# A change to a kernel

A Trainium2 kernel in Tile. Each change is traced through the code before it is run; then its result is given, and at the end why.

## The inputs

From the reference program:

~~~python
kernel_name = 'mk_sandwich_d1_jaxref_r4_4ece8e'
~~~

The reference program's inputs, by name, type and shape:

~~~text
L0_attn_x: float32 [16, 512, 256]
L0_attn_in_proj_w: float32 [1288, 256]
L0_attn_conv_w: float32 [768, 4]
L0_attn_conv_b: float32 [768]
L0_attn_dt_bias: float32 [8]
L0_attn_A_log: float32 [8]
L0_attn_D: float32 [8]
L0_attn_norm_w: float32 [512]
L0_attn_out_proj_w: float32 [256, 512]
L0_ffn_W1: float32 [1024, 256]
L0_ffn_b1: float32 [1024]
L0_ffn_W2: float32 [256, 1024]
L0_ffn_b2: float32 [256]
~~~

## The kernel

This version passes the check below.

~~~python
from contextlib import ExitStack
import concourse.bass as bass
import concourse.tile as tile
from concourse import mybir
from concourse.masks import make_identity
from concourse._compat import with_exitstack
F32 = mybir.dt.float32
AF = mybir.ActivationFunctionType
ALU = mybir.AluOpType
AX = mybir.AxisListType
PSUM = bass.MemoryType.PSUM
P = 128
L = 512
NC = L // P
DM = 256
DI = 512
NST = 128
NH = 8
HD = 64
CONV = DI + 2 * NST
NCV = CONV // P
DPROJ = 2 * DI + 2 * NST + NH
FF = 1024
NF = FF // P
EPS = 1e-5
ATANH = [1.0 / k for k in (17, 15, 13, 11, 9, 7, 5, 3)]
@with_exitstack
def mamba_ffn_kernel(
    ctx: ExitStack,
    tc: tile.TileContext,
    x: bass.AP,
    w_in: bass.AP,
    conv_w: bass.AP,
    conv_b: bass.AP,
    dt_bias: bass.AP,
    a_log: bass.AP,
    d_skip: bass.AP,
    norm_w: bass.AP,
    w_out: bass.AP,
    w1: bass.AP,
    b1: bass.AP,
    w2: bass.AP,
    b2: bass.AP,
    out: bass.AP,
):
    nc = tc.nc
    NB = x.shape[0]
    const = ctx.enter_context(tc.tile_pool(name="const", bufs=1))
    io = ctx.enter_context(tc.tile_pool(name="io", bufs=4))
    sa = ctx.enter_context(tc.tile_pool(name="sa", bufs=2))
    three = ctx.enter_context(tc.tile_pool(name="three", bufs=3))
    one = ctx.enter_context(tc.tile_pool(name="one", bufs=1))
    big = ctx.enter_context(tc.tile_pool(name="big", bufs=4))
    sb = ctx.enter_context(tc.tile_pool(name="sb", bufs=2))
    small = ctx.enter_context(tc.tile_pool(name="small", bufs=3))
    ps_a = ctx.enter_context(tc.tile_pool(name="ps_a", bufs=2, space=PSUM))
    ps_tr = ctx.enter_context(tc.tile_pool(name="ps_tr", bufs=2, space=PSUM))
    ps_y = ctx.enter_context(tc.tile_pool(name="ps_y", bufs=2, space=PSUM))
    ps_c = ctx.enter_context(tc.tile_pool(name="ps_c", bufs=2, space=PSUM))
    xin = {}
    def load_x(b):
        xt = io.tile([P, NC, DM], F32, tag="xin", name=f"xin_{b}")
        nc.sync.dma_start(xt, x[b].rearrange("(c p) d -> p c d", p=P))
        xin[b] = xt
    load_x(0)
    ident = const.tile([P, P], F32)
    make_identity(nc, ident)
    ones = const.tile([P, P], F32)
    nc.gpsimd.memset(ones, 1.0)
    incl = const.tile([P, P], F32)
    nc.gpsimd.affine_select(
        out=incl, in_=ones, compare_op=ALU.is_ge, fill=0.0, base=0,
        pattern=[[1, P]], channel_multiplier=-1,
    )
    after = const.tile([P, P], F32)
    nc.gpsimd.affine_select(
        out=after, in_=ones, compare_op=ALU.is_gt, fill=0.0, base=0,
        pattern=[[-1, P]], channel_multiplier=1,
    )
    mhalf = const.tile([P, NC], F32)
    nc.gpsimd.memset(mhalf, -0.5)
    win_sb = const.tile([P, 2, DPROJ], F32)
    win_v = w_in.rearrange("(k p) n -> p k n", p=P)
    nc.sync.dma_start(win_sb[:, :, DI : DI + CONV], win_v[:, :, DI : DI + CONV])
    cw_sb = const.tile([P, NCV, 4], F32)
    nc.scalar.dma_start(cw_sb, conv_w)
    cb_sb = const.tile([P, NCV], F32)
    nc.scalar.dma_start(cb_sb, conv_b)
    nc.sync.dma_start(win_sb[:, :, 0:DI], win_v[:, :, 0:DI])
    nc.sync.dma_start(win_sb[:, :, DI + CONV :], win_v[:, :, DI + CONV :])
    dtb = const.tile([P, NH], F32)
    nc.scalar.dma_start(dtb, dt_bias.partition_broadcast(P))
    alog = const.tile([P, NH], F32)
    nc.scalar.dma_start(alog, a_log.partition_broadcast(P))
    dsk = const.tile([P, NH], F32)
    nc.scalar.dma_start(dsk, d_skip.partition_broadcast(P))
    nw_sb = const.tile([P, DI // P], F32)
    nc.scalar.dma_start(nw_sb, norm_w)
    b1_sb = const.tile([P, NF], F32)
    nc.scalar.dma_start(b1_sb, b1)
    b2_sb = const.tile([P, DM], F32)
    nc.scalar.dma_start(b2_sb, b2.partition_broadcast(P))
    wo_sb = const.tile([P, DI // P, DM], F32)
    nc.sync.dma_start(wo_sb, w_out.rearrange("(k p) n -> p k n", p=P))
    w1_sb = const.tile([P, 2, FF], F32)
    nc.sync.dma_start(w1_sb, w1.rearrange("(k p) n -> p k n", p=P))
    w2_sb = const.tile([P, NF, DM], F32)
    nc.sync.dma_start(w2_sb, w2.rearrange("(k p) n -> p k n", p=P))
    negA = const.tile([P, NH], F32)
    nc.scalar.activation(negA, alog, AF.Exp)
    nc.vector.tensor_scalar_mul(negA, negA, -1.0)
    def fold_norm():
        for k in range(DI // P):
            nc.vector.tensor_scalar_mul(wo_sb[:, k, :], wo_sb[:, k, :], nw_sb[:, k : k + 1])
    def ternary(w, n):
        part = small.tile([P, 1], F32, tag="tpart", name=f"tpart_{n}")
        nc.vector.tensor_reduce(part, w, AX.XY, ALU.add, apply_absolute_value=True)
        tot = ps_tr.tile([P, 512], F32, tag="tr", name=f"ttot_{n}")
        nc.tensor.matmul(tot[:, 0:1], ones, part, start=True, stop=True)
        half = small.tile([P, 1], F32, tag="thalf", name=f"thalf_{n}")
        nc.vector.tensor_scalar(half, tot[:, 0:1], 1.0 / (DM * FF), 1e-8, ALU.mult, ALU.max)
        nc.vector.tensor_scalar_mul(half, half, 0.5)
        nhalf = small.tile([P, 1], F32, tag="tnhalf", name=f"tnhalf_{n}")
        nc.vector.tensor_scalar_mul(nhalf, half, -1.0)
        flat = w.rearrange("p k n -> p (k n)")
        for q in range(2):
            wq = flat[:, q * 1024 : (q + 1) * 1024]
            low = one.tile([P, 1024], F32, tag="r", name=f"tlow_{n}_{q}")
            nc.vector.tensor_scalar(low, wq, nhalf, None, ALU.is_lt)
            nc.vector.scalar_tensor_tensor(low, wq, half, low, ALU.is_gt, ALU.subtract)
            nc.vector.tensor_sub(low, low, wq)
            nc.vector.tensor_add(wq, wq, low)
    def row_stats(src, name):
        st = small.tile([P, NC, 6], F32, tag="st", name=f"st_{name}")
        mv = small.tile([P, NC, 2], F32, tag="mv", name=f"mv_{name}")
        for c in range(NC):
            nc.vector.bn_stats(st[:, c, :], src[:, c, :])
            nc.vector.bn_aggr(mv[:, c, :], st[:, c, :])
        rs = small.tile([P, NC], F32, tag="rs", name=f"rs_{name}")
        nc.vector.tensor_scalar_add(rs, mv[:, :, 1], EPS)
        nc.gpsimd.tensor_tensor(rs, rs, mhalf, ALU.pow)
        return mv, rs
    def normalized(dst, src, name):
        mv, rs = row_stats(src, name)
        for c in range(NC):
            nc.vector.tensor_scalar(
                dst[:, c, :], src[:, c, :], mv[:, c, 0:1], rs[:, c : c + 1],
                ALU.subtract, ALU.mult,
            )
    def transposed(dst, src, name):
        for k in range(2):
            pt = ps_tr.tile([P, 512], F32, tag="tr", name=f"pt_{name}_{k}")
            for c in range(NC):
                nc.tensor.transpose(
                    pt[:, c * P : (c + 1) * P], src[:, c, k * P : (k + 1) * P], ident
                )
            nc.scalar.copy(dst[:, k, :], pt)
    def heads(t):
        return t.rearrange("p (h d) -> p h d", h=NH)
    def stage_a(b):
        if b + 1 < NB:
            load_x(b + 1)
        x1 = three.tile([P, NC, DM], F32, tag="x1", name=f"x1_{b}")
        normalized(x1, xin[b], f"a{b}")
        x1T = one.tile([P, 2, L], F32, tag="x1T", name=f"x1T_{b}")
        transposed(x1T, x1, f"a{b}")
        yield 0.9
        pdt = ps_tr.tile([P, 512], F32, tag="tr", name=f"pdt_{b}")
        for c in range(NC):
            for k in range(2):
                nc.tensor.matmul(
                    pdt[:, c * NH : (c + 1) * NH],
                    x1T[:, k, c * P : (c + 1) * P],
                    win_sb[:, k, DI + CONV :],
                    start=(k == 0), stop=(k == 1),
                )
        dt = sa.tile([P, NC, NH], F32, tag="dt", name=f"dt_{b}")
        nc.vector.tensor_tensor(
            dt, pdt[:, 0 : NC * NH].rearrange("p (c h) -> p c h", c=NC),
            dtb.unsqueeze(1).to_broadcast([P, NC, NH]), ALU.add,
        )
        yield 1.7
        xbc = sa.tile([P, NCV, L], F32, tag="xbc", name=f"xbc_{b}")
        zs = three.tile([P, NC, DI], F32, tag="zs", name=f"zs_{b}")
        seqs[b] = dict(x1=x1, dt=dt, xbc=xbc, zs=zs)
        for m in range(NCV):
            pm = ps_a.tile([P, L], F32, tag="a", name=f"pm_{b}_{m}")
            for k in range(2):
                nc.tensor.matmul(
                    pm, win_sb[:, k, DI + m * P : DI + (m + 1) * P], x1T[:, k, :],
                    start=(k == 0), stop=(k == 1),
                )
            cv = sb.tile([P, L], F32, tag="cv", name=f"cv_{b}_{m}", bufs=3)
            nc.scalar.activation(cv, pm, AF.Copy, scale=cw_sb[:, m, 3:4])
            for j in range(1, 4):
                nc.vector.scalar_tensor_tensor(
                    cv[:, j:], pm[:, 0 : L - j], cw_sb[:, m, 3 - j : 4 - j], cv[:, j:],
                    ALU.mult, ALU.add,
                )
            yield 1.7
            if m < NC:
                pz = ps_a.tile([P, L], F32, tag="a", name=f"pz_{b}_{m}")
                for k in range(2):
                    nc.tensor.matmul(
                        pz, x1T[:, k, m * P : (m + 1) * P], win_sb[:, k, 0:DI],
                        start=(k == 0), stop=(k == 1),
                    )
                nc.scalar.activation(zs[:, m, :], pz, AF.Silu)
            nc.scalar.activation(xbc[:, m, :], cv, AF.Silu, bias=cb_sb[:, m : m + 1])
            if m < NC:
                yield 1.7
    def stage_b1(b):
        dt = seqs[b]["dt"]
        e = small.tile([P, NC, NH], F32, tag="sp_e", name=f"sp_e_{b}")
        nc.vector.scalar_tensor_tensor(e, dt, -1.0, dt, ALU.mult, ALU.max)
        nc.scalar.activation(e, e, AF.Exp, scale=-1.0)
        z = small.tile([P, NC, NH], F32, tag="sp_z", name=f"sp_z_{b}")
        nc.vector.tensor_scalar_add(z, e, 2.0)
        nc.vector.reciprocal(z, z)
        nc.vector.tensor_mul(z, z, e)
        nc.vector.tensor_mul(e, z, z)
        acc = small.tile([P, NC, NH], F32, tag="sp_a", name=f"sp_a_{b}")
        nc.vector.tensor_scalar_mul(acc, e, ATANH[0])
        for k in ATANH[1:]:
            nc.vector.scalar_tensor_tensor(acc, acc, k, e, ALU.add, ALU.mult)
        nc.vector.scalar_tensor_tensor(acc, acc, 1.0, z, ALU.add, ALU.mult)
        nc.vector.tensor_scalar_max(dt, dt, 0.0)
        nc.vector.scalar_tensor_tensor(dt, acc, 2.0, dt, ALU.mult, ALU.add)
        a = small.tile([P, NC, NH], F32, tag="a", name=f"a_{b}")
        nc.vector.tensor_tensor(a, dt, negA.unsqueeze(1).to_broadcast([P, NC, NH]), ALU.mult)
        pd = ps_tr.tile([P, 512], F32, tag="tr", name=f"pd_{b}")
        W = NC * NH
        af = a.rearrange("p c h -> p (c h)")
        for i, tri in enumerate((incl, after, ones)):
            nc.tensor.matmul(pd[:, i * W : (i + 1) * W], tri, af, start=True, stop=True)
        dec = small.tile([P, 3, NC, NH], F32, tag="dec", name=f"dec_{b}")
        nc.scalar.activation(dec.rearrange("p i c h -> p (i c h)"), pd[:, 0 : 3 * W], AF.Exp)
        yield 0.5
        mts = []
        for c in range(NC):
            n = f"{b}_{c}"
            r = one.tile([P, NH, P], F32, tag="r", name=f"r_{n}")
            nc.gpsimd.tensor_tensor(
                r, incl.unsqueeze(1).to_broadcast([P, NH, P]),
                a[:, c, :].unsqueeze(2).to_broadcast([P, NH, P]), ALU.mult,
            )
            mt = big.tile([P, NH, P], F32, tag="mt", name=f"mt_{n}")
            for q in range(2):
                hs = slice(4 * q, 4 * q + 4)
                pe = ps_a.tile([P, 512], F32, tag="a", name=f"pe_{n}_{q}")
                nc.tensor.matmul(
                    pe, after, r[:, hs, :].rearrange("p h t -> p (h t)"), start=True, stop=True
                )
                nc.scalar.activation(mt[:, hs, :].rearrange("p h t -> p (h t)"), pe, AF.Exp)
                yield 0.85
            mts.append(mt)
        seqs[b].update(dec=dec, mts=mts)
    def stage_b2(b):
        s = seqs[b]
        dt, xbc, zs, dec, mts = s["dt"], s["xbc"], s["zs"], s["dec"], s["mts"]
        def over_d(t):
            return t.unsqueeze(2).to_broadcast([P, NH, HD])
        ss = small.tile([P, NC], F32, tag="ss", name=f"ss_{b}")
        def prepare(c):
            n = f"{b}_{c}"
            tok = slice(c * P, (c + 1) * P)
            px = ps_tr.tile([P, 512], F32, tag="tr", name=f"px_{n}")
            for m in range(4):
                nc.tensor.transpose(px[:, m * P : (m + 1) * P], xbc[:, m, tok], ident)
            xdt = sb.tile([P, DI], F32, tag="xdt", name=f"xdt_{n}")
            nc.vector.tensor_tensor(heads(xdt), heads(px), over_d(dt[:, c, :]), ALU.mult)
            xd = sb.tile([P, DI], F32, tag="xd", name=f"xd_{n}")
            nc.vector.tensor_tensor(heads(xd), heads(px), over_d(dsk), ALU.mult)
            pg = ps_tr.tile([P, 512], F32, tag="tr", name=f"pg_{n}")
            nc.tensor.matmul(pg[:, 0:P], xbc[:, 4, tok], xbc[:, 5, tok], start=True, stop=True)
            nc.tensor.transpose(pg[:, P : 2 * P], xbc[:, 4, tok], ident)
            cbt = sb.tile([P, P], F32, tag="cbt", name=f"cbt_{n}")
            nc.vector.tensor_tensor(cbt, pg[:, 0:P], incl, ALU.mult)
            bT = xend = None
            if c < NC - 1:
                bT = sb.tile([P, P], F32, tag="bT", name=f"bT_{n}")
                nc.vector.tensor_copy(bT, pg[:, P : 2 * P])
                xend = sb.tile([P, DI], F32, tag="xend", name=f"xend_{n}")
                nc.gpsimd.tensor_tensor(
                    heads(xend), heads(xdt), over_d(dec[:, 1, c, :]), ALU.mult
                )
            nc.vector.tensor_tensor(
                mts[c], mts[c], cbt.unsqueeze(1).to_broadcast([P, NH, P]), ALU.mult
            )
            return xdt, xd, bT, xend
        state = None
        ready = prepare(0)
        yield 0.8
        for c in range(NC):
            n = f"{b}_{c}"
            tok = slice(c * P, (c + 1) * P)
            xdt, xd, bT, xend = ready
            if c < NC - 1:
                pst = ps_y.tile([P, DI], F32, tag="y", name=f"pst_{n}")
                nc.tensor.matmul(pst, bT, xend, start=True, stop=True)
                nstate = sb.tile([P, DI], F32, tag="state", name=f"state_{n}")
                if c == 0:
                    nc.vector.tensor_copy(nstate, pst)
                else:
                    nc.gpsimd.tensor_tensor(
                        heads(nstate), heads(state), over_d(dec[:, 2, c, :]), ALU.mult
                    )
                    nc.vector.tensor_tensor(nstate, pst, nstate, ALU.add)
                yield 0.9
                ready = prepare(c + 1)
                yield 0.8
            py = ps_y.tile([P, DI], F32, tag="y", name=f"py_{n}")
            for h in range(NH):
                nc.tensor.matmul(
                    py[:, h * HD : (h + 1) * HD], mts[c][:, h, :], xdt[:, h * HD : (h + 1) * HD],
                    start=True, stop=True,
                )
            y = sb.tile([P, DI], F32, tag="yt", name=f"y_{n}")
            nc.vector.tensor_tensor(y, py, xd, ALU.add)
            yield 1.7
            if c > 0:
                pi = ps_y.tile([P, DI], F32, tag="y", name=f"pi_{n}")
                nc.tensor.matmul(pi, xbc[:, 5, tok], state, start=True, stop=True)
                yi = one.tile([P, DI], F32, tag="yi", name=f"yi_{n}")
                nc.vector.tensor_tensor(heads(yi), heads(pi), over_d(dec[:, 0, c, :]), ALU.mult)
                nc.vector.tensor_tensor(y, y, yi, ALU.add)
            nc.gpsimd.tensor_tensor(zs[:, c, :], y, zs[:, c, :], ALU.mult)
            sq = one.tile([P, DI], F32, tag="sq", name=f"sq_{n}")
            nc.scalar.activation(sq, zs[:, c, :], AF.Square, accum_out=ss[:, c : c + 1])
            if c < NC - 1:
                state = nstate
            if c > 0:
                yield 0.9
        rms = small.tile([P, NC], F32, tag="rms", name=f"rms_{b}")
        nc.vector.tensor_scalar(rms, ss, 1.0 / DI, EPS, ALU.mult, ALU.add)
        nc.gpsimd.tensor_tensor(rms, rms, mhalf, ALU.pow)
        s["rms"] = rms
    def stage_c1(b):
        s = seqs[b]
        g, rms, x1 = s["zs"], s["rms"], s["x1"]
        att = one.tile([P, NC, DM], F32, tag="att", name=f"att_{b}")
        for c in range(NC):
            pt = ps_tr.tile([P, 512], F32, tag="tr", name=f"pgt_{b}_{c}")
            for k in range(4):
                nc.tensor.transpose(
                    pt[:, k * P : (k + 1) * P], g[:, c, k * P : (k + 1) * P], ident
                )
            gT = sb.tile([P, 4, P], F32, tag="gT", name=f"gT_{b}_{c}")
            nc.scalar.copy(gT.rearrange("p k t -> p (k t)"), pt)
            yield 0.5
            po = ps_c.tile([P, L], F32, tag="c", name=f"po_{b}_{c}")
            for k in range(4):
                nc.tensor.matmul(
                    po[:, 0:DM], gT[:, k, :], wo_sb[:, k, :], start=(k == 0), stop=(k == 3)
                )
            nc.vector.scalar_tensor_tensor(
                att[:, c, :], po[:, 0:DM], rms[:, c : c + 1], x1[:, c, :], ALU.mult, ALU.add
            )
            yield 1.7
        x2 = one.tile([P, NC, DM], F32, tag="x2", name=f"x2_{b}")
        normalized(x2, att, f"c{b}")
        nc.vector.tensor_tensor(x2, x2, xin[b], ALU.add)
        yield 3.0
        x3 = one.tile([P, NC, DM], F32, tag="att", name=f"x3_{b}")
        normalized(x3, x2, f"f{b}")
        yield 3.0
        x3T = one.tile([P, 2, L], F32, tag="x3T", name=f"x3T_{b}")
        transposed(x3T, x3, f"f{b}")
        s.update(x2=x2, x3T=x3T)
        yield 0.9
    def stage_c2(b):
        s = seqs.pop(b)
        x2, x3T = s["x2"], s["x3T"]
        hT = one.tile([P, NF, L], F32, tag="hT", name=f"hT_{b}")
        for f in range(NF):
            ph = ps_c.tile([P, L], F32, tag="c", name=f"ph_{b}_{f}")
            for k in range(2):
                nc.tensor.matmul(
                    ph, w1_sb[:, k, f * P : (f + 1) * P], x3T[:, k, :],
                    start=(k == 0), stop=(k == 1),
                )
            nc.scalar.activation(hT[:, f, :], ph, AF.Gelu, bias=b1_sb[:, f : f + 1])
            yield 1.7
        o = one.tile([P, NC, DM], F32, tag="o", name=f"o_{b}")
        for c in range(NC):
            pf = ps_c.tile([P, L], F32, tag="c", name=f"pf_{b}_{c}")
            for f in range(NF):
                nc.tensor.matmul(
                    pf[:, 0:DM], hT[:, f, c * P : (c + 1) * P], w2_sb[:, f, :],
                    start=(f == 0), stop=(f == NF - 1),
                )
                if f == NF // 2 - 1:
                    yield 1.7
            nc.vector.tensor_tensor(o[:, c, :], pf[:, 0:DM], b2_sb, ALU.add)
            yield 1.7
        normalized(o, o, f"o{b}")
        nc.gpsimd.tensor_tensor(o, o, x2, ALU.add)
        nc.sync.dma_start(out[b].rearrange("(c p) d -> p c d", p=P), o)
        yield 0.1
    def chain(*stages):
        for st in stages:
            yield from st
    def interleave(*streams):
        live = [[g, w, lo, hi, 0.0] for g, w, lo, hi in streams]
        while live:
            at = [lo + (hi - lo) * done / w for _, w, lo, hi, done in live]
            i = at.index(min(at))
            step = next(live[i][0], None)
            if step is None:
                live.pop(i)
            else:
                live[i][4] += step
    seqs = {}
    A_WORK, B1_WORK, B2_WORK, C1_WORK, C2_WORK = 19.6, 7.3, 15.5, 15.7, 27.3
    with tc.manual_schedule(engines={mybir.EngineType.Activation}):
        interleave((stage_a(0), A_WORK, 0.0, 1.0))
        fold_norm()
        ternary(w1_sb, 1)
        ternary(w2_sb, 2)
        for i in range(NB + 1):
            first, second = [], []
            head = []
            work = 0.0
            if i < NB:
                head.append(stage_b1(i))
                work += B1_WORK
            if i + 1 < NB:
                head.append(stage_a(i + 1))
                work += A_WORK
            if head:
                first.append((chain(*head), work, 0.0, 1.0))
            if i > 0:
                first.append((stage_c1(i - 1), C1_WORK, 0.0, 0.7))
                second.append((stage_c2(i - 1), C2_WORK, 0.0, 1.0))
            if i < NB:
                second.append((stage_b2(i), B2_WORK, 0.0, 0.9))
            interleave(*first)
            interleave(*second)
def kernel(
    L0_attn_x, L0_attn_in_proj_w, L0_attn_conv_w, L0_attn_conv_b, L0_attn_dt_bias, L0_attn_A_log,
    L0_attn_D, L0_attn_norm_w, L0_attn_out_proj_w, L0_ffn_W1, L0_ffn_b1, L0_ffn_W2, L0_ffn_b2,
):
    import numpy as np
    import concourse.bacc as bacc
    from concourse.bass_utils import run_bass_kernel_spmd
    def columns(v):
        return np.asarray(v).reshape(-1, P).T
    laid_out = {
        "x": L0_attn_x,
        "w_in": np.asarray(L0_attn_in_proj_w).T,
        "conv_w": np.asarray(L0_attn_conv_w).reshape(NCV, P, 4).transpose(1, 0, 2),
        "conv_b": columns(L0_attn_conv_b),
        "dt_bias": L0_attn_dt_bias,
        "a_log": L0_attn_A_log,
        "d_skip": L0_attn_D,
        "norm_w": columns(L0_attn_norm_w),
        "w_out": np.asarray(L0_attn_out_proj_w).T,
        "w1": np.asarray(L0_ffn_W1).T,
        "b1": columns(L0_ffn_b1),
        "w2": np.asarray(L0_ffn_W2).T,
        "b2": L0_ffn_b2,
    }
    nc = bacc.Bacc("TRN2", target_bir_lowering=False, num_devices=1)
    arrays, args = {}, []
    for name, v in laid_out.items():
        v = np.ascontiguousarray(v)
        arrays[f"in_{name}"] = v
        args.append(
            nc.dram_tensor(f"in_{name}", v.shape, mybir.dt.from_np(v.dtype), kind="ExternalInput").ap()
        )
    shape = arrays["in_x"].shape
    args.append(nc.dram_tensor("out_0", shape, F32, kind="ExternalOutput").ap())
    with tile.TileContext(nc) as tc:
        mamba_ffn_kernel(tc, *args)
    r = run_bass_kernel_spmd(nc, [arrays], core_ids=[0])
    return r.results[0]["out_0"]
~~~

## The check

Each version is built for the chip and then run in the instruction-level simulator with its race detector on. The run must end, and the outputs must be finite and agree with the reference within bounds. A version can fail by a data race, a semaphore race, a deadlock, NaN or inf, wrong values, a read of memory that it has not written, or a refusal by the build. The simulator fills memory that was never written with NaN and refuses most reads of bytes that still belong to an earlier tile. Tile gives a tile its slot at its first write; tiles of one tag take their slots in the order in which the code first writes them, while other ready work may be reordered; a deadlock over slots is found when the kernel is built.

## Change 1, to the kernel above

~~~diff
--- before.py
+++ after.py
@@ -5,6 +5,7 @@
 from concourse.masks import make_identity
 from concourse._compat import with_exitstack
 F32 = mybir.dt.float32
+BF16 = mybir.dt.bfloat16
 AF = mybir.ActivationFunctionType
 ALU = mybir.AluOpType
 AX = mybir.AxisListType
@@ -46,13 +47,14 @@
     nc = tc.nc
     NB = x.shape[0]
     const = ctx.enter_context(tc.tile_pool(name="const", bufs=1))
-    io = ctx.enter_context(tc.tile_pool(name="io", bufs=4))
+    io = ctx.enter_context(tc.tile_pool(name="io", bufs=3))
     sa = ctx.enter_context(tc.tile_pool(name="sa", bufs=2))
     three = ctx.enter_context(tc.tile_pool(name="three", bufs=3))
     one = ctx.enter_context(tc.tile_pool(name="one", bufs=1))
     big = ctx.enter_context(tc.tile_pool(name="big", bufs=4))
     sb = ctx.enter_context(tc.tile_pool(name="sb", bufs=2))
     small = ctx.enter_context(tc.tile_pool(name="small", bufs=3))
+    dram = ctx.enter_context(tc.tile_pool(name="dram", bufs=2, space=bass.MemoryType.DRAM))
     ps_a = ctx.enter_context(tc.tile_pool(name="ps_a", bufs=2, space=PSUM))
     ps_tr = ctx.enter_context(tc.tile_pool(name="ps_tr", bufs=2, space=PSUM))
     ps_y = ctx.enter_context(tc.tile_pool(name="ps_y", bufs=2, space=PSUM))
@@ -62,7 +64,8 @@
         xt = io.tile([P, NC, DM], F32, tag="xin", name=f"xin_{b}")
         nc.sync.dma_start(xt, x[b].rearrange("(c p) d -> p c d", p=P))
         xin[b] = xt
-    load_x(0)
+    for b in range(min(3, NB)):
+        load_x(b)
     ident = const.tile([P, P], F32)
     make_identity(nc, ident)
     ones = const.tile([P, P], F32)
@@ -77,6 +80,28 @@
         out=after, in_=ones, compare_op=ALU.is_gt, fill=0.0, base=0,
         pattern=[[-1, P]], channel_multiplier=1,
     )
+    euler = const.tile([P, NC * NH], F32)
+    nc.gpsimd.memset(euler, 2.718281828459045)
+    rhs_e = const.tile([P, NC, NH, P], BF16)
+    nc.vector.memset(rhs_e.rearrange("p c h t -> p (c h t)"), 0.0)
+    for j in range(3):
+        for c in range(NC):
+            nc.gpsimd.affine_select(
+                out=rhs_e[:, c], in_=rhs_e[:, c], compare_op=ALU.not_equal, fill=-1.0, base=-j,
+                pattern=[[-3, NH], [0, P]], channel_multiplier=1,
+            )
+    lhs_e = const.tile([P, NC, P], BF16)
+    nc.vector.memset(lhs_e, 0.0)
+    nc.vector.memset(lhs_e[0:27], 1.0)
+    never = const.tile([P, P], BF16)
+    nc.vector.memset(never, 0.0)
+    nc.gpsimd.affine_select(
+        out=never, in_=never, compare_op=ALU.is_ge, fill=-1e30, base=0,
+        pattern=[[-1, P]], channel_multiplier=1,
+    )
+    eyes = const.tile([P, 4, P], BF16)
+    for h in range(4):
+        nc.vector.tensor_copy(eyes[:, h, :], ident)
     mhalf = const.tile([P, NC], F32)
     nc.gpsimd.memset(mhalf, -0.5)
     win_sb = const.tile([P, 2, DPROJ], F32)
@@ -123,9 +148,10 @@
         nhalf = small.tile([P, 1], F32, tag="tnhalf", name=f"tnhalf_{n}")
         nc.vector.tensor_scalar_mul(nhalf, half, -1.0)
         flat = w.rearrange("p k n -> p (k n)")
+        work = one.tile([P, NF, L], F32, tag="hT", name=f"tlow_{n}")
         for q in range(2):
             wq = flat[:, q * 1024 : (q + 1) * 1024]
-            low = one.tile([P, 1024], F32, tag="r", name=f"tlow_{n}_{q}")
+            low = work[:, 2 * q : 2 * q + 2, :].rearrange("p f t -> p (f t)")
             nc.vector.tensor_scalar(low, wq, nhalf, None, ALU.is_lt)
             nc.vector.scalar_tensor_tensor(low, wq, half, low, ALU.is_gt, ALU.subtract)
             nc.vector.tensor_sub(low, low, wq)
@@ -158,8 +184,6 @@
     def heads(t):
         return t.rearrange("p (h d) -> p h d", h=NH)
     def stage_a(b):
-        if b + 1 < NB:
-            load_x(b + 1)
         x1 = three.tile([P, NC, DM], F32, tag="x1", name=f"x1_{b}")
         normalized(x1, xin[b], f"a{b}")
         x1T = one.tile([P, 2, L], F32, tag="x1T", name=f"x1T_{b}")
@@ -180,10 +204,31 @@
             dtb.unsqueeze(1).to_broadcast([P, NC, NH]), ALU.add,
         )
         yield 1.7
+        W = NC * NH
+        df = dt.rearrange("p c h -> p (c h)")
+        e = small.tile([P, W], F32, tag="sp_e", name=f"sp_e_{b}")
+        nc.vector.scalar_tensor_tensor(e, df, -1.0, df, ALU.mult, ALU.min)
+        nc.gpsimd.tensor_tensor(e, euler, e, ALU.pow)
+        z = small.tile([P, W], F32, tag="sp_z", name=f"sp_z_{b}")
+        nc.vector.tensor_scalar_add(z, e, 2.0)
+        nc.vector.reciprocal(z, z)
+        nc.vector.tensor_mul(z, z, e)
+        nc.vector.tensor_mul(e, z, z)
+        acc = small.tile([P, W], F32, tag="sp_a", name=f"sp_a_{b}")
+        nc.vector.tensor_scalar_mul(acc, e, ATANH[0])
+        for k in ATANH[1:]:
+            nc.vector.scalar_tensor_tensor(acc, acc, k, e, ALU.add, ALU.mult)
+        nc.vector.scalar_tensor_tensor(acc, acc, 1.0, z, ALU.add, ALU.mult)
+        nc.vector.tensor_scalar_max(df, df, 0.0)
+        nc.vector.scalar_tensor_tensor(df, acc, 2.0, df, ALU.mult, ALU.add)
+        a = small.tile([P, NC, NH], F32, tag="a", name=f"a_{b}")
+        nc.vector.tensor_tensor(a, dt, negA.unsqueeze(1).to_broadcast([P, NC, NH]), ALU.mult)
         xbc = sa.tile([P, NCV, L], F32, tag="xbc", name=f"xbc_{b}")
         zs = three.tile([P, NC, DI], F32, tag="zs", name=f"zs_{b}")
         seqs[b] = dict(x1=x1, dt=dt, xbc=xbc, zs=zs)
         for m in range(NCV):
+            if m == 4:
+                sums_of(b, a)
             pm = ps_a.tile([P, L], F32, tag="a", name=f"pm_{b}_{m}")
             for k in range(2):
                 nc.tensor.matmul(
@@ -209,52 +254,56 @@
             nc.scalar.activation(xbc[:, m, :], cv, AF.Silu, bias=cb_sb[:, m : m + 1])
             if m < NC:
                 yield 1.7
-    def stage_b1(b):
-        dt = seqs[b]["dt"]
-        e = small.tile([P, NC, NH], F32, tag="sp_e", name=f"sp_e_{b}")
-        nc.vector.scalar_tensor_tensor(e, dt, -1.0, dt, ALU.mult, ALU.max)
-        nc.scalar.activation(e, e, AF.Exp, scale=-1.0)
-        z = small.tile([P, NC, NH], F32, tag="sp_z", name=f"sp_z_{b}")
-        nc.vector.tensor_scalar_add(z, e, 2.0)
-        nc.vector.reciprocal(z, z)
-        nc.vector.tensor_mul(z, z, e)
-        nc.vector.tensor_mul(e, z, z)
-        acc = small.tile([P, NC, NH], F32, tag="sp_a", name=f"sp_a_{b}")
-        nc.vector.tensor_scalar_mul(acc, e, ATANH[0])
-        for k in ATANH[1:]:
-            nc.vector.scalar_tensor_tensor(acc, acc, k, e, ALU.add, ALU.mult)
-        nc.vector.scalar_tensor_tensor(acc, acc, 1.0, z, ALU.add, ALU.mult)
-        nc.vector.tensor_scalar_max(dt, dt, 0.0)
-        nc.vector.scalar_tensor_tensor(dt, acc, 2.0, dt, ALU.mult, ALU.add)
-        a = small.tile([P, NC, NH], F32, tag="a", name=f"a_{b}")
-        nc.vector.tensor_tensor(a, dt, negA.unsqueeze(1).to_broadcast([P, NC, NH]), ALU.mult)
-        pd = ps_tr.tile([P, 512], F32, tag="tr", name=f"pd_{b}")
+    def sums_of(b, a):
         W = NC * NH
         af = a.rearrange("p c h -> p (c h)")
+        pd = ps_tr.tile([P, 512], F32, tag="tr", name=f"pd_{b}")
         for i, tri in enumerate((incl, after, ones)):
             nc.tensor.matmul(pd[:, i * W : (i + 1) * W], tri, af, start=True, stop=True)
+        nc.tensor.matmul(pd[0:W, 3 * W : 3 * W + P], af, incl, start=True, stop=True)
+        sums = small.tile([P, 3, W], F32, tag="sums", name=f"sums_{b}")
+        nc.vector.tensor_copy(sums.rearrange("p i w -> p (i w)"), pd[:, 0 : 3 * W])
+        cum = pd[0:W, 3 * W : 3 * W + P]
+        cp = small.tile([W, 3, P], BF16, tag="cp", name=f"cp_{b}", bufs=1)
+        rest = small.tile([W, P], F32, tag="cr", name=f"cr_{b}", bufs=1)
+        nc.vector.tensor_copy(cp[:, 0, :], cum)
+        nc.vector.tensor_sub(rest, cum, cp[:, 0, :])
+        nc.vector.tensor_copy(cp[:, 1, :], rest)
+        nc.vector.tensor_sub(cp[:, 2, :], rest, cp[:, 1, :])
+        away = dram.tile([NC, NH, 3, P], BF16, tag="away", name=f"away_{b}")
+        nc.sync.dma_start(away.rearrange("c h j t -> (c h) j t"), cp)
+        nc.sync.dma_start(
+            lhs_e[0:24], away.rearrange("c h j t -> (h j) c t")
+        )
+        nc.sync.dma_start(
+            rhs_e[24:27].rearrange("j c h t -> j (c h) t"),
+            away.rearrange("c h j t -> j (c h) t"),
+        )
+        seqs[b]["sums"] = sums
+    def stage_b1(b):
+        s = seqs[b]
         dec = small.tile([P, 3, NC, NH], F32, tag="dec", name=f"dec_{b}")
-        nc.scalar.activation(dec.rearrange("p i c h -> p (i c h)"), pd[:, 0 : 3 * W], AF.Exp)
-        yield 0.5
+        nc.scalar.activation(
+            dec.rearrange("p i c h -> p (i c h)"), s["sums"].rearrange("p i w -> p (i w)"), AF.Exp
+        )
         mts = []
         for c in range(NC):
             n = f"{b}_{c}"
-            r = one.tile([P, NH, P], F32, tag="r", name=f"r_{n}")
-            nc.gpsimd.tensor_tensor(
-                r, incl.unsqueeze(1).to_broadcast([P, NH, P]),
-                a[:, c, :].unsqueeze(2).to_broadcast([P, NH, P]), ALU.mult,
-            )
             mt = big.tile([P, NH, P], F32, tag="mt", name=f"mt_{n}")
             for q in range(2):
                 hs = slice(4 * q, 4 * q + 4)
                 pe = ps_a.tile([P, 512], F32, tag="a", name=f"pe_{n}_{q}")
                 nc.tensor.matmul(
-                    pe, after, r[:, hs, :].rearrange("p h t -> p (h t)"), start=True, stop=True
+                    pe, lhs_e[:, c, :], rhs_e[:, c, hs, :].rearrange("p h t -> p (h t)"),
+                    start=True, stop=False,
+                )
+                nc.tensor.matmul(
+                    pe, never, eyes.rearrange("p h t -> p (h t)"), start=False, stop=True
                 )
                 nc.scalar.activation(mt[:, hs, :].rearrange("p h t -> p (h t)"), pe, AF.Exp)
-                yield 0.85
+                yield 0.45
             mts.append(mt)
-        seqs[b].update(dec=dec, mts=mts)
+        s.update(dec=dec, mts=mts)
     def stage_b2(b):
         s = seqs[b]
         dt, xbc, zs, dec, mts = s["dt"], s["xbc"], s["zs"], s["dec"], s["mts"]
@@ -274,8 +323,6 @@
             pg = ps_tr.tile([P, 512], F32, tag="tr", name=f"pg_{n}")
             nc.tensor.matmul(pg[:, 0:P], xbc[:, 4, tok], xbc[:, 5, tok], start=True, stop=True)
             nc.tensor.transpose(pg[:, P : 2 * P], xbc[:, 4, tok], ident)
-            cbt = sb.tile([P, P], F32, tag="cbt", name=f"cbt_{n}")
-            nc.vector.tensor_tensor(cbt, pg[:, 0:P], incl, ALU.mult)
             bT = xend = None
             if c < NC - 1:
                 bT = sb.tile([P, P], F32, tag="bT", name=f"bT_{n}")
@@ -285,7 +332,7 @@
                     heads(xend), heads(xdt), over_d(dec[:, 1, c, :]), ALU.mult
                 )
             nc.vector.tensor_tensor(
-                mts[c], mts[c], cbt.unsqueeze(1).to_broadcast([P, NH, P]), ALU.mult
+                mts[c], mts[c], pg[:, 0:P].unsqueeze(1).to_broadcast([P, NH, P]), ALU.mult
             )
             return xdt, xd, bT, xend
         state = None
@@ -325,8 +372,7 @@
                 nc.vector.tensor_tensor(heads(yi), heads(pi), over_d(dec[:, 0, c, :]), ALU.mult)
                 nc.vector.tensor_tensor(y, y, yi, ALU.add)
             nc.gpsimd.tensor_tensor(zs[:, c, :], y, zs[:, c, :], ALU.mult)
-            sq = one.tile([P, DI], F32, tag="sq", name=f"sq_{n}")
-            nc.scalar.activation(sq, zs[:, c, :], AF.Square, accum_out=ss[:, c : c + 1])
+            nc.scalar.activation(y, zs[:, c, :], AF.Square, accum_out=ss[:, c : c + 1])
             if c < NC - 1:
                 state = nstate
             if c > 0:
@@ -360,6 +406,8 @@
         x2 = one.tile([P, NC, DM], F32, tag="x2", name=f"x2_{b}")
         normalized(x2, att, f"c{b}")
         nc.vector.tensor_tensor(x2, x2, xin[b], ALU.add)
+        if b + 3 < NB:
+            load_x(b + 3)
         yield 3.0
         x3 = one.tile([P, NC, DM], F32, tag="att", name=f"x3_{b}")
         normalized(x3, x2, f"f{b}")
@@ -411,7 +459,7 @@
             else:
                 live[i][4] += step
     seqs = {}
-    A_WORK, B1_WORK, B2_WORK, C1_WORK, C2_WORK = 19.6, 7.3, 15.5, 15.7, 27.3
+    A_WORK, B1_WORK, B2_WORK, C1_WORK, C2_WORK = 19.6, 3.6, 15.5, 15.7, 27.3
     with tc.manual_schedule(engines={mybir.EngineType.Activation}):
         interleave((stage_a(0), A_WORK, 0.0, 1.0))
         fold_norm()
~~~

### Trace

1. The diff in order.
 - `BF16` is named; `io` goes from 4 buffers to 3; a `dram` pool with 2 buffers is added.
 - Up to three `load_x` calls run at the start. The one in `stage_a` goes, and `load_x(b + 3)` appears in `stage_c1`.
 - New constants: `euler`, `rhs_e`, `lhs_e`, `never`, `eyes`.
 - `ternary` scratch moves from tag `r` to tag `hT`.
 - Softplus moves from `stage_b1` to `stage_a`, with a GpSimd pow for Exp.
 - `sums_of` at `m == 4` fills `pd` columns 0:224, `sums`, `cp`, `rest`, `away`, and parts of `lhs_e` and `rhs_e`.
 - `stage_b1` builds `pe` from two bf16 matmuls; `r` is gone.
 - `cbt` is gone and `mts[c]` multiplies by `pg[:, 0:P]`. `sq` is gone and Square writes `y`. `B1_WORK` is 3.6.

2. Do three `xin` slots suffice? Slots 0, 1, 2 take batches 0, 1, 2. Batch 0 is last read by `nc.vector.tensor_tensor(x2, x2, xin[b], ALU.add)` in `stage_c1(0)`, at i=1, and `load_x(3)` follows that line. `stage_a(3)` runs at i=2. In general `load_x(b+3)` is traced at i=b+1 and used at i=b+2. `stage_c2` reads `x2`, not `xin`. No tile needs a slot whose release is traced later, so nothing cycles.

3. The constants. For `rhs_e` the affine value is p - 3h - j; where it is 0 the fill is -1. After j=0,1,2, rows 3h, 3h+1, 3h+2 hold -1 for head h: rows 0..2 for h=0, rows 21..23 for h=7. Rows 24..127 stay 0. `lhs_e` is 0 everywhere, then 1 in rows 0..26. Every byte of both is written. The engine memset starts at partition 0; only DMAs start at partition 24.

4. `never[p, i]` keeps 0 where p - i >= 0, else -1e30, which bf16 can represent. The second matmul gives out[s,(h,t)] = sum_k never[k,s] eye[k,t] = never[t,s], so -1e30 where s > t. Zero times -1e30 is zero, so no NaN arises. `eyes` has 4·128 = 512 columns, matching `pe`.

5. Does the first matmul rebuild the old exponent? Formerly `after` keeps k > s and `incl` keeps k <= t, giving cum[t] - cum[s] for t >= s. Now rows 3h+j give -part_j(cum_h[s]), and rows 24+j give 1·part_j(cum_h[t]). The sum agrees. For s=2, t=5 it is a3+a4+a5, as before. On the diagonal the parts cancel. Three bf16 parts carry about 24 bits, so the loss is near fp32 rounding of cum.

6. `cum`: `af` is [128,32] stationary and `incl` is [128,128], so the output is [32,128] in `pd[0:32, 96:224]`, 224·4 = 896 bytes, one bank. Each of the four matmuls is a complete group with start. The Trainium skill's PSUM page states that first_mm clears bits and not data, so earlier columns survive. `pe` has start=True then start=False over the same 512 columns, so the second adds.

7. Split operands: `cp[:, 0, :]` copies PSUM to bf16 SBUF; `rest` subtracts one PSUM and one SBUF input; `cp[:, 2, :]` takes two SBUF inputs starting at partition 0. No narrow write enters PSUM, and none of these is a reduction.

8. DRAM layout: `away` strides are c 3072, h 384, j 128, t 1. "(c h) j t" is [32,3,128], equal to `cp`. "(h j) c t" merges because 384 = 3·128, giving [24,4,128], equal to `lhs_e[0:24]`. "j (c h) t" merges because 3072 = 8·384, giving [3,32,128], equal to the `rhs_e[24:27]` view. Partitions are in dim 0 of each SBUF side.

9. Can the readback pass the write? The same sync queue does not order this readback after the write; the DMA page requires a completion wait. `away` is a pool tile, so Tile tracks the read after write and inserts the waits.

10. `lhs_e` and `rhs_e` have one copy. Could batch i+1 overwrite batch i early? `chain(*head)` exhausts `stage_b1(i)` before `stage_a(i + 1)` begins, so all eight `pe` matmuls are traced before `sums_of(i+1)` and the write-after-read waits point backwards. For i=0, `stage_a(0)` finishes first. At the last i, only c1 and c2 run. `seqs[b]` exists before m reaches 4.

11. Softplus: min(-x, x) = -|x|; `euler` to that power is exp(-|x|), with the base first, as in the `rs`, `mhalf` pow. Both operands are [128,32] in SBUF, legal on GpSimd. The series then runs in the former order. `dt` is finished before b2 reads it, and `negA` is written before the stages.

12. Masking without `cbt`: Exp of about -1e30 is 0, so `mts` is 0 for s > t and `pg` is finite. For t >= s the exponent is non-positive up to rounding. The product has one PSUM input, `pg`; the transpose into its bank is ordered by Tile's bank tracking.

13. Square overwriting `y`: GpSimd reads `y` first, and the ScalarE write waits for that read. ACT follows code order. y_2 waits for Square of chunk 0, traced earlier. `ternary` scratch takes 16384 bytes of `hT`, ranges 0:1024 and 1024:2048, before hT_0; no slot cycle.

14. Space, bytes per partition, small tiles rounded to 32.
 - const: old 34208, new 8192+1024+256+1024+128 = 10624, together 44832.
 - io 12288; sa 24832; three 36864.
 - one: 4096·5 + 2048 + 16384 = 38912.
 - big 16384; sb 31744.
 - small 6080, including sums 1152, cp 768, cr 512.
 - The sum is 211936 against about 212,800 (about 208 KiB), leaving about 900. Growth over the passing version is 13056 - 11264 = 1792. PSUM stays at 8 banks. It fits by this count, with a thin margin.

15. Neighbours on the queues: cp's single slot is freed by its DMA to `away`, which needs nothing later. On sync, `load_x(b+3)` waits for a VectorE add traced before it. The removed `stage_b1` Exp leaves `dec` reading `sums`, which stays live among three slots.

16. Forecast: no certain fault was found. The riskiest access is the rewrite of the single `lhs_e`/`rhs_e` by DMA through `away`, closed by `first.append((chain(*head), work, 0.0, 1.0))` with Tile's tracked waits. What doubt remains lies in the space margin of about 900 bytes. The version is expected to pass.

Verdict before the run: it passes the check (chance of passing: 84 in 100).

### Result

The version passed the check. It also gave the right result on a Trainium2 chip.

## Why change 1 passed

A near version produced NaN or inf:

~~~text
NonfiniteError: dt.float32@pe_0_0_0_382_set:[[512, 128], [1, 512]]_acted has 23 nonfinite elements, 0.03509521484375%
~~~

From that version to this one:

~~~diff
--- before.py
+++ after.py
@@ -94,4 +94,13 @@
     nc.vector.memset(lhs_e, 0.0)
     nc.vector.memset(lhs_e[0:27], 1.0)
+    never = const.tile([P, P], BF16)
+    nc.vector.memset(never, 0.0)
+    nc.gpsimd.affine_select(
+        out=never, in_=never, compare_op=ALU.is_ge, fill=-1e30, base=0,
+        pattern=[[-1, P]], channel_multiplier=1,
+    )
+    eyes = const.tile([P, 4, P], BF16)
+    for h in range(4):
+        nc.vector.tensor_copy(eyes[:, h, :], ident)
     mhalf = const.tile([P, NC], F32)
     nc.gpsimd.memset(mhalf, -0.5)
@@ -286,10 +295,12 @@
                 pe = ps_a.tile([P, 512], F32, tag="a", name=f"pe_{n}_{q}")
                 nc.tensor.matmul(
-                    pe, lhs_e[:, c, :],
-                    rhs_e[:, c, hs, :].rearrange("p h t -> p (h t)"),
-                    start=True, stop=True,
+                    pe, lhs_e[:, c, :], rhs_e[:, c, hs, :].rearrange("p h t -> p (h t)"),
+                    start=True, stop=False,
+                )
+                nc.tensor.matmul(
+                    pe, never, eyes.rearrange("p h t -> p (h t)"), start=False, stop=True
                 )
                 nc.scalar.activation(mt[:, hs, :].rearrange("p h t -> p (h t)"), pe, AF.Exp)
-                yield 0.25
+                yield 0.45
             mts.append(mt)
         s.update(dec=dec, mts=mts)
@@ -313,6 +324,4 @@
             nc.tensor.matmul(pg[:, 0:P], xbc[:, 4, tok], xbc[:, 5, tok], start=True, stop=True)
             nc.tensor.transpose(pg[:, P : 2 * P], xbc[:, 4, tok], ident)
-            cbt = sb.tile([P, P], F32, tag="cbt", name=f"cbt_{n}")
-            nc.vector.tensor_tensor(cbt, pg[:, 0:P], incl, ALU.mult)
             bT = xend = None
             if c < NC - 1:
@@ -323,6 +332,6 @@
                     heads(xend), heads(xdt), over_d(dec[:, 1, c, :]), ALU.mult
                 )
-            nc.vector.scalar_tensor_tensor(
-                mts[c], mts[c], 1.0, cbt.unsqueeze(1).to_broadcast([P, NH, P]), ALU.min, ALU.mult
+            nc.vector.tensor_tensor(
+                mts[c], mts[c], pg[:, 0:P].unsqueeze(1).to_broadcast([P, NH, P]), ALU.mult
             )
             return xdt, xd, bT, xend
@@ -451,5 +460,5 @@
                 live[i][4] += step
     seqs = {}
-    A_WORK, B1_WORK, B2_WORK, C1_WORK, C2_WORK = 19.6, 2.0, 15.5, 15.7, 27.3
+    A_WORK, B1_WORK, B2_WORK, C1_WORK, C2_WORK = 19.6, 3.6, 15.5, 15.7, 27.3
     with tc.manual_schedule(engines={mybir.EngineType.Activation}):
         interleave((stage_a(0), A_WORK, 0.0, 1.0))
~~~

The most fragile place is the exponent for s > t. The old `pe` summed `after` against masked `r`, so it never became positive by this route. The new first matmul yields cum[t] - cum[s] for every pair. `a` is a positive `dt` times a negative `negA`, so cum falls with t, and the difference is positive for s > t and may pass the fp32 range of Exp.

The second matmul, `pe, never, eyes.rearrange("p h t -> p (h t)"), start=False, stop=True`, adds never[t,s], which is -1e30 exactly where s > t and 0 elsewhere. It adds because the first matmul has `start=True` over the same 512 columns; the PSUM page gives that rule. Exp then returns 0 there.

The near version lacked that matmul. Its message names the `_acted` result of `pe_0_0_0`, shape 128 by 512: 23 of 65536 elements are nonfinite, which is 0.0351%. There the cap `ALU.min` at 1.0 and `incl` in `cbt` came after Exp, so the product could be finite while the intermediate was already inf. The deciding rule, no nonfinite activation result on the way, is the message's; the need for a mask or cap before Exp follows from the code.

The trace in hindsight. The forecast was right. Steps 4, 6 and 12 decided it: the mask is -1e30 for s > t, the two matmuls accumulate, and Exp of the masked sum is 0. Step 12 did not state that the unmasked exponent is positive there.

Step 10 is false in "all eight `pe` matmuls": there are eight `pe` tiles and sixteen matmuls, eight of which read `lhs_e` and `rhs_e`. Its ordering argument stands.

The space sum of 211936 bytes, the margin of about 900 and the growth of 1792 recount correctly. The pass settles the doubt over that margin, and the chip run gave the right result as well. No step rested on left-out lines.

To carry over. When a masked sum inside an exponential is replaced by a difference of cumulative sums, check the sign of the exponent in the discarded triangle and, where it may pass the fp32 range of Exp, that a mask or cap acts before Exp and not only on its result.
